# A change to a kernel

A Trainium2 kernel in Tile. Each change is traced through the code before it is run; then its result is given, and at the end why.

## The kernel

This version passes the check below. Parts that the changes do not touch are left out, as marked.

~~~python
import itertools
import math
from contextlib import ExitStack
import numpy as np
import concourse.bass as bass
import concourse.tile as tile
from concourse import mybir
from concourse._compat import with_exitstack
from concourse.masks import make_identity
F32 = mybir.dt.float32
AF = mybir.ActivationFunctionType
ALU = mybir.AluOpType
AX = mybir.AxisListType
PSUM = bass.MemoryType.PSUM
P = 128
D = 256
T = 1024
NT = T // P
EPS = 1e-5
MASKED = 1e30
TOP = 3e38
NH, HD, DR = 16, 16, 32
NPAIR = NH // 2
KD = HD + DR
# ... lines 25 to 29 left out
DEPTH, HEADS, DH, WINDOW = 2, 8, 64, 128
# ... lines 31 to 34 left out
CH = 512
# ... lines 36 to 38 left out
        self.nc, self.pattern, self.n = nc, pattern, 0
# ... lines 40 to 74 left out
):
    nc = tc.nc
    B = x.shape[0]
    const = ctx.enter_context(tc.tile_pool(name="const", bufs=1))
    dram = ctx.enter_context(tc.tile_pool(name="dram", bufs=1, space=bass.MemoryType.DRAM))
    ident = const.tile([P, P], F32, name="ident")
    make_identity(nc, ident)
    half = const.tile([P, 16], F32, name="half")
# ... lines 83 to 106 left out
                ps = psum.tile([P, 512], F32, tag="mm", name=f"psn{b}_{g}_{c}")
# ... lines 108 to 110 left out
    def mla(ctx: ExitStack, verdict):
        wp = ctx.enter_context(tc.tile_pool(name="w_mla", bufs=1))
        p1 = ctx.enter_context(tc.tile_pool(name="p1", bufs=1))
# ... lines 114 to 116 left out
        late = ctx.enter_context(tc.tile_pool(name="late", bufs=1))
        small = ctx.enter_context(tc.tile_pool(name="small1", bufs=2))
        pscore = ctx.enter_context(tc.tile_pool(name="pscore", bufs=2, space=PSUM))
        pacc = ctx.enter_context(tc.tile_pool(name="pacc", bufs=1, space=PSUM))
        psum = ctx.enter_context(tc.tile_pool(name="psum1", bufs=2, space=PSUM))
        of = (even, odd)
# ... lines 123 to 156 left out
        for dst, src, plain in ((wqr, wqrope, (1, 1, 0, 0)), (wkr, wkrope.unsqueeze(1), (1, 0, 1, 0))):
# ... lines 158 to 177 left out
        vs = []
# ... lines 179 to 183 left out
        ers = [late.tile([P, 1280 + 2048 * c], F32, name=f"er{c}") for c in range(2)]
        most = wp.tile([P, B * 12], F32, name="most")
        least = wp.tile([P, B * 12], F32, name="least")
        class Batch:
# ... lines 188 to 192 left out
            def statistics(self, n, part):
# ... lines 194 to 210 left out
                self.found.append((mv, rstd))
            def normalise(self, n, part):
                mv, rstd = self.found[n]
                if part == 0:
                    if n == 0:
                        self.xn = []
                    self.xn.append(p1.tile([P, 4, D], F32, tag="xn", name=f"xn{self.b}_{n}", bufs=3))
                xn = self.xn[n]
                for i in (2 * part, 2 * part + 1):
                    nc.vector.tensor_scalar(
                        xn[:, i, :], self.x[:, 4 * n + i, :], mv[:, i, 0:1], rstd[:, i : i + 1],
                        ALU.subtract, ALU.mult,
                    )
            def turn(self, n):
                if n == 0:
                    self.xnT = p1.tile([P, 2, T], F32, tag="xnT", name=f"xnT{self.b}")
                for c in range(2):
                    ps = psum.tile([P, 512], F32, tag="mm", name=f"psn{self.b}_{n}_{c}")
# ... lines 229 to 231 left out
            def dense(self, name, ws, rhs, n, c):
                if c == 0:
                    self.sums[name, n] = psum.tile([P, 512], F32, tag="mm", name=f"{name}{self.b}_{n}")
                ps = self.sums[name, n]
                times(ps, ws[c], rhs[c][:, HALF[n]], c == 0, c == len(ws) - 1)
                return self.sums.pop((name, n)) if c == len(ws) - 1 else None
            def down(self, n, c):
                if n == c == 0:
                    self.xnc = [self.xnT[:, 0, :], self.xnT[:, 1, :]]
                    self.ckvT = p1.tile([P, T], F32, tag="ckvT", name=f"ckvT{self.b}")
# ... lines 242 to 244 left out
            def rope_q(self, n, c):
                if n == c == 0:
                    self.rq = p1.tile([P, T], F32, tag="rq", name=f"rq{self.b}")
                ps = self.dense("psrq", [wqr[:, 0, :], wqr[:, 1, :]], self.xnc, n, c)
                if ps is not None:
                    nc.vector.tensor_tensor(self.rq[:, HALF[n]], ps, tab[:, 0, HALF[n]], ALU.mult)
            def rope_k(self, n):
                if n == 0:
                    self.rk = p1.tile([P, T], F32, tag="rk", name=f"rk{self.b}")
                ps = self.dense("psrk", [wkr[:, 0, :]], [self.ckvT], n, 0)
                nc.vector.tensor_tensor(self.rk[:, HALF[n]], ps, tab[:, 1, HALF[n]], ALU.mult)
            def query(self, m, n, c):
                if m == 0 and n == 1 and c == 0:
                    self.q = of[self.b % 2].tile([P, 2, T], F32, tag="q", name=f"q{self.b}")
                ps = self.dense(f"psq{m}_", [wq[:, 0, m, :], wq[:, 1, m, :]], self.xnc, n, c)
                if ps is not None:
                    on_a(self.q[:, m, HALF[n]], ps)
            def keys(self, m, n):
                if n == 0:
                    if m == 0:
                        self.k = []
                    for e in range(2):
                        g = 2 * m + e
                        self.k.append(of[self.b % 2].tile([P, T], F32, tag=f"k{g}", name=f"k{self.b}_{g}"))
                ps = self.dense(f"psk{m}_", [wk[:, m, :]], [self.ckvT], n, 0)
                for e in range(2):
                    nc.scalar.activation(
                        self.k[2 * m + e][:, HALF[n]], ps, AF.Identity, scale=mask[:, e : e + 1]
                    )
            def value(self, g):
                self.v = vs[self.b % 2]
                ps = psum.tile([P, 512], F32, tag="mm", name=f"psv{self.b}_{g}")
# ... lines 277 to 283 left out
            def block(self, c, kb):
                q0 = max(c * 512, kb * P)
                w = (c + 1) * 512 - q0
# ... lines 287 to 291 left out
                return q0, w, ers[c][:, at : at + w]
            def rotary(self, c, kb):
                q0, w, er = self.block(c, kb)
                ps = psum.tile([P, 512], F32, tag="mm", name=f"psR{self.b}_{c}_{kb}")
                times(ps[:, :w], self.rk[:, kb * P : (kb + 1) * P], self.rq[:, q0 : q0 + w], True, True)
                n = 12 * self.b + 8 * (1 - c) + kb
                nc.scalar.activation(er, ps[:, :w], AF.Exp, scale=SCALE, accum_out=most[:, n : n + 1])
                nc.vector.tensor_reduce(least[:, n : n + 1], er, AX.X, ALU.min)
                if q0 == kb * P:
                    nc.gpsimd.affine_select(
                        out=er[:, :P], in_=er[:, :P], pattern=[[1, P]],
                        compare_op=ALU.is_ge, fill=0.0, base=0, channel_multiplier=-1,
                    )
            def start(self):
                b = self.b
                self.onat = late.tile([P, NT, NH, HD], F32, tag="onat", name=f"onat{b}")
                self.rs = small.tile([P, NT, NH], F32, tag="rs", name=f"rs{b}")
                self.acc = {}
            def scores(self, key, parts):
                two = [pscore.tile([P, 2, 512], F32, tag="sc", name=f"sc{self.b}_{key}_{i}") for i in range(2)]
                lo = 0
                for c, g, kb in parts:
                    q0, w, _ = self.block(c, kb)
                    for n in range(4):
                        rows = slice(32 * n, 32 * n + 32)
                        nc.tensor.matmul(
                            two[n // 2][:, n % 2, lo : lo + w], self.k[g][rows, kb * P : (kb + 1) * P],
                            self.q[rows, g // 2, q0 : q0 + w], start=True, stop=True,
                        )
                    lo += w
                pts = []
                for i, sc in enumerate(two):
                    pt = late.tile([P, 2, 512], F32, tag="pt", name=f"pt{self.b}_{key}_{i}", bufs=6)
                    nc.scalar.activation(pt, sc, AF.Exp, scale=SCALE)
                    pts.append(pt)
                return pts
            def turned(self, parts, pts):
# ... lines 329 to 333 left out
                er = er.unsqueeze(1)
                for pt in pts:
                    t = pt.rearrange("p j (s w) -> p (j s) w", w=w)
                    nc.vector.tensor_tensor(t, t, er.to_broadcast([P, 1024 // w, w]), ALU.mult)
            def values(self, parts, pts):
                lo, ended = 0, []
                for c, g, kb in parts:
                    q0, w, _ = self.block(c, kb)
                    if kb == 0:
                        self.acc[g] = pacc.tile([P, 512], F32, tag=f"acc{g % 2}", name=f"acc{self.b}_{c}_{g}")
                    for n in range(4):
                        h = 4 * g + n
                        nc.tensor.matmul(
                            self.acc[g][32 * n : 32 * n + 32, q0 - c * 512 :],
                            self.v[:, kb, h * VW : h * VW + 32], pts[n // 2][:, n % 2, lo : lo + w],
                            start=(kb == 0), stop=(kb == 4 * c + 3),
                        )
                    lo += w
                    if kb == 4 * c + 3:
                        oT = late.tile([P, 512], F32, tag="oaT", name=f"oaT{self.b}_{c}_{g}", bufs=2)
                        on_a(oT, self.acc.pop(g))
                        ended.append((c, g, oT))
                return ended
            def finished(self, c, g, oT):
                ps = psum.tile([P, 4, 4, 32], F32, tag="mm", name=f"pst{self.b}_{c}_{g}")
                for i in range(4):
                    flip(ps[:, i].rearrange("p h d -> p (h d)"), oT[:, i * P : (i + 1) * P])
                r = self.rs[:, 4 * c : 4 * c + 4, 4 * g : 4 * g + 4]
                nc.vector.reciprocal(r, ps[:, :, :, HD])
                nc.vector.tensor_tensor(
                    self.onat[:, 4 * c : 4 * c + 4, 4 * g : 4 * g + 4, :], ps[:, :, :, :HD],
                    r.unsqueeze(3).to_broadcast([P, 4, 4, HD]), ALU.mult,
                )
            def out_turn(self, t):
                if t == 4:
                    self.oTs, self.adds = {}, {}
                elif t == 0:
                    verdict(self.rs.rearrange("p t h -> p (t h)"), f"a{self.b}")
                ps = psum.tile([P, 4, P], F32, tag="mm", name=f"pso{self.b}_{t}")
                for i in range(4):
                    flat = self.onat[:, t + i // 2].rearrange("p h d -> p (h d)")
                    flip(ps[:, i, :], flat[:, (i % 2) * P : (i % 2 + 1) * P])
                self.oTs[t] = late.tile([P, 4, P], F32, tag="oT", name=f"oT{self.b}_{t}", bufs=2)
                on_a(self.oTs[t], ps)
            def out_add(self, t, i):
                if i == 0:
                    self.adds[t] = psum.tile([P, 2, D], F32, tag="mm", name=f"psx{self.b}_{t}")
                ps = self.adds[t]
                for c in range(2):
                    times(ps[:, i], self.oTs[t][:, 2 * i + c, :], wout[:, c, :], c == 0, c == 1)
                if i == 1:
                    del self.oTs[t], self.adds[t]
                    two = slice(t, t + 2)
# ... lines 387 to 389 left out
        def at(step, who, name, *args):
            beside.setdefault(step, []).append((who, name, args))
        for step, who, *what in (
            (0, 1, "load"), (0, 0, "query", 1, 1, 0), (0, 0, "query", 1, 1, 1),
            (1, 0, "value", 2),
            (2, 0, "keys", 1, 0),
            (3, 0, "keys", 1, 1), (3, 1, "statistics", 0, 0),
# ... lines 397 to 404 left out
            (12, 0, "rotary", 0, 2), (12, 1, "turn", 0), (12, 1, "normalise", 1, 0),
# ... lines 406 to 408 left out
            (16, 1, "turn", 1),
# ... lines 410 to 416 left out
            (24, 1, "keys", 0, 0), (24, 1, "value", 0),
            (25, 1, "value", 1),
            (26, 1, "keys", 0, 1),
# ... lines 420 to 428 left out
        ):
            at(step, who, *what)
        batches = [Batch(b) for b in range(B)]
        def do(b, step, only=(-1, 0, 1)):
            for who, name, args in beside.get(step, []):
                if who in only and 0 <= b + who < B:
                    getattr(batches[b + who], name)(*args)
        units = []
        for c in (1, 0):
            for g in (0, 2):
                k0 = 4 * c
                units += [[(c, i, kb)] for kb in range(k0 + 1) for i in (g, g + 1)]
                units.append([(c, g, k0 + 2), (c, g + 1, k0 + 2)])
                units += [[(c, i, k0 + 1), (c, i, k0 + 3)] for i in (g, g + 1)]
        for step in range(len(units)):
            do(-1, step)
        E = mybir.EngineType
        line, done = [], []
        with tc.manual_schedule(engines={E.PE, E.DVE, E.Activation, E.Pool}):
            for b in range(B + 1):
                for step in range(len(units) if b < B else 9):
                    if b < B:
                        if step == 0:
                            batches[b].start()
                        line.append((batches[b], units[step], batches[b].scores(step, units[step])))
                    if len(line) > 1 or b == B:
                        for bt, unit, pts in line[-2 : -1] if b < B else line[-1:] if step == 0 else []:
                            bt.turned(unit, pts)
                    ended = []
                    if len(line) > 2 or b == B and line:
                        bt, unit, pts = line.pop(0)
                        ended = [(bt, e) for e in bt.values(unit, pts)]
                    if done:
                        bt, e = done.pop(0)
                        bt.finished(*e)
                    done += ended
                    do(b, step)
        ok = small.tile([P, 2, B * 12], F32, tag="okr", name="okr", bufs=1)
        nc.vector.tensor_scalar(ok[:, 0, :], most, TURN, None, ALU.is_le)
        nc.vector.tensor_scalar(ok[:, 1, :], least, 1 / TURN, None, ALU.is_ge)
        verdict.add(ok.rearrange("p m n -> p (m n)"), "turn")
    ST = CH // P
    NF = HID // P
    FULL = NF * P
    REST = HID - FULL
    def local(ctx: ExitStack, verdict):
        wa = ctx.enter_context(tc.tile_pool(name="w_att", bufs=1))
        small = ctx.enter_context(tc.tile_pool(name="small3", bufs=4))
        px = ctx.enter_context(tc.tile_pool(name="l_x", bufs=3))
        pxT = ctx.enter_context(tc.tile_pool(name="l_xT", bufs=2))
# ... lines 479 to 485 stand in the diff
        ones = p1.tile([P, 32], F32, name="ones_l")
        nc.gpsimd.memset(ones, 1.0)
        rest_hid = p1.tile([P, CH], F32, name="rest_hid")
        nc.gpsimd.memset(rest_hid, 0.0)
        nc.gpsimd.memset(rest_hid[32:64], 1.0)
        stats = p1.tile([P, 2, B * DEPTH * NT], F32, name="stats")
        xs = [dram.tile([P, NT, D], F32, tag=f"xs{b}", name=f"xs{b}") for b in range(B)]
        ys = [dram.tile([T + 1, D], F32, tag=f"y{i}", name=f"y{i}") for i in range(3)]
        zero = p1.tile([1, P], F32, name="zero")
        nc.gpsimd.memset(zero, 0.0)
        for y in ys:
            nc.sync.dma_start(y[0:1, P:], zero)
        H = DH // 2
        def load_attention(l):
            w = {}
            w["qkv"] = wa.tile([P, 2, 3 * INNER], F32, tag="qkv", name=f"l_qkv{l}")
            nc.sync.dma_start(w["qkv"], wqkv[l].rearrange("(c p) e -> p c e", p=P))
            for name, src in (("cos", xpos_cos), ("sin", xpos_sin)):
                w[name] = wa.tile([P, NT, 2, DH], F32, tag=name, name=f"l_{name}{l}")
                nc.scalar.dma_start(w[name], src)
                f = wa.tile([P, 2, DH], F32, tag=f"f{name}", name=f"l_f{name}{l}")
                for i, sc_ in enumerate((q_scale, k_scale)):
# ... lines 508 to 512 left out
                nc.vector.tensor_tensor(
                    w[name], w[name], f.unsqueeze(1).to_broadcast([P, NT, 2, DH]), ALU.mult
                )
            return w
        def load_o(l):
            w = wa.tile([P, 4, D], F32, tag="o", name=f"l_o{l}")
            for g in range(2):
                for j in range(4):
                    h = 4 * g + j
                    nc.sync.dma_start(
                        w[32 * j : 32 * j + 32, 2 * g : 2 * g + 2],
                        wo[l, h * DH : (h + 1) * DH].rearrange("(a p) e -> p a e", a=2),
# ... lines 525 to 563 left out
        def load_x2(b, n):
            xt = p1.tile([P, ST, D], F32, tag="x2", name=f"x2_{b}_{n}")
# ... lines 566 to 578 left out
        def normalise(t, found):
            mv, rstd = found
            for i in range(ST):
                nc.vector.tensor_scalar(
                    t[:, i, :], t[:, i, :], mv[:, i, 0:1], rstd[:, i : i + 1], ALU.subtract, ALU.mult
                )
        def turn(dst, off, t, key, w=None):
            for c in range(2):
                ps = psum.tile([P, CH], F32, tag="mm", name=f"pst{key}_{c}")
                for i in range(ST):
                    nc.tensor.transpose(ps[:, i * P : (i + 1) * P], t[:, i, c * P : (c + 1) * P], ident)
                if w is None:
                    evac(dst[:, c, off : off + CH], ps)
                else:
                    nc.scalar.activation(
                        dst[:, c, off : off + CH], ps, AF.Identity, scale=w["gain"][:, c : c + 1],
                        bias=w["shift"][:, c : c + 1],
                    )
        def stream(b, l):
            xs_ = px.tile([P, NT, D], F32, tag="xs", name=f"xs{b}_{l}")
            parts = [slice(ST * n, ST * n + ST) for n in range(NCH)]
# ... lines 600 to 611 left out
            for n in range(NCH):
                turn(xT, 1 + n * CH, xs_[:, parts[n]], f"s{b}_{l}_{n}")
                yield xs_, xT
        qT = p1.tile([P, 4, T], F32, name="qT")
# ... lines 616 to 618 left out
        turns = itertools.cycle(pairs)
        class Pass:
            def __init__(self, n, l, b, w, x_, xT):
                self.n, self.l, self.b, self.w, self.x_, self.xT = n, l, b, w, x_, xT
                self.y = ys[n % 3]
                self.hs, self.rot, self.vs, self.kTs, self.pts, self.oTs = {}, {}, {}, {}, {}, {}
            def key(self, i):
                return f"{self.b}_{self.l}_{i}"
            def left(self, i):
                return (self.xT[:, 0, 1 + i * P : 1 + (i + 1) * P], self.xT[:, 1, i * P : (i + 1) * P])
            def qk(self, i):
                key, w = self.key(i), self.w
                A, S = w["cos"], w["sin"]
                qk = next(turns).rearrange("p (n j) (m d) -> p n (j m) d", n=2, d=DH)
                for n in range(2):
                    for c in range(2):
                        nc.tensor.matmul(
                            qk[:, n].rearrange("p h d -> p (h d)"), self.left(i)[c],
                            w["qkv"][:, c, n * INNER : (n + 1) * INNER], start=(c == 0), stop=(c == 1),
                        )
                sq = p1.tile([P, 2, HEADS, DH], F32, tag="sq", name=f"sq{key}")
                nc.scalar.activation(sq, qk, AF.Square)
                t1 = p1.tile([P, 2, HEADS, DH], F32, tag="t1", name=f"t1{key}", bufs=3)
                nc.vector.tensor_tensor(t1, qk, A[:, i].unsqueeze(2).to_broadcast([P, 2, HEADS, DH]), ALU.mult)
                t2 = p1.tile([P, 2, HEADS, DH], F32, tag="t2", name=f"t2{key}")
                for lo, hi in ((0, H), (H, 0)):
                    nc.vector.tensor_tensor(
                        t2[:, :, :, lo : lo + H], qk[:, :, :, hi : hi + H],
                        S[:, i, :, lo : lo + H].unsqueeze(2).to_broadcast([P, 2, HEADS, H]), ALU.mult,
                    )
                ss = small.tile([P, 2, HEADS], F32, tag="ss", name=f"ss{key}")
                nc.vector.tensor_reduce(ss, sq, AX.X, ALU.add)
                nc.vector.tensor_scalar(ss, ss, 1e-24, None, ALU.max)
                rn = small.tile([P, 2, HEADS], F32, tag="rn", name=f"rn{key}")
                rsqrt(rn.rearrange("p i h -> p (i h)"), ss.rearrange("p i h -> p (i h)"), 2 * HEADS)
                nc.gpsimd.tensor_tensor(t1, t1, t2, ALU.add)
                nc.gpsimd.tensor_tensor(t1, t1, rn.unsqueeze(3).to_broadcast([P, 2, HEADS, DH]), ALU.mult)
                self.rot[i] = t1
            def v(self, i):
                key = self.key(i)
                pv = psum.tile([P, INNER], F32, tag="mm", name=f"pv{key}")
                for c in range(2):
                    nc.tensor.matmul(
                        pv, self.left(i)[c], self.w["qkv"][:, c, 2 * INNER :], start=(c == 0), stop=(c == 1)
# ... lines 663 to 727 stand in the diff
                    oTs[i // 2] = p2.tile([P, 4, 2 * P], F32, tag="oT", name=f"oT{key}")
                at = self.n * NT + i
# ... lines 730 to 740 stand in the diff
                two = slice(2 * n, 2 * n + 2)
                ps = psum.tile([P, 2, D], F32, tag="mm", name=f"psw{key}_{n}")
                for i in range(2):
                    for c in range(4):
                        nc.tensor.matmul(
                            ps[:, i, :], oT[:, c, i * P : (i + 1) * P], self.w["o"][:, c, :],
                            start=(c == 0), stop=(c == 3),
                        )
                nc.vector.tensor_tensor(x_[:, two], ps, x_[:, two], ALU.add)
                rows = slice(2 * n * P, (2 * n + 2) * P)
                nc.sync.dma_start(y[rows, :P].rearrange("(t p) d -> p t d", p=P), x_[:, two, :P])
                rows = slice(2 * n * P + 1, (2 * n + 2) * P + 1)
                nc.sync.dma_start(y[rows, P:].rearrange("(t p) d -> p t d", p=P), x_[:, two, P:])
                m, o = divmod(2 * n + 2, ST)
                if o == 0:
                    self.hs[m - 1] = p2.tile([P, ST, D], F32, tag="h", name=f"h{key}_{m - 1}")
                    rows = slice((m - 1) * CH, m * CH)
                    nc.sync.dma_start(self.hs[m - 1], y[rows].rearrange("(t p) d -> p t d", p=P))
        passes = [(l, b) for l in range(DEPTH) for b in range(B)]
        made = {}
        chunks = [(n, m) for n in range(len(passes)) for m in range(NCH)]
        ds, found = {}, {}
        def look_at_chunk(k):
            if k < len(chunks):
                n, m = chunks[k]
                found[k] = statistics(made[n].hs[m], f"h{made[n].key(m)}")
        def norm_chunk(k):
            if k < len(chunks):
                n, m = chunks[k]
                normalise(made[n].hs[m], found.pop(k))
        def turn_chunk(k, w):
            if k < len(chunks):
                n, m = chunks[k]
                ds[k] = p2.tile([P, 2, CH], F32, tag="d", name=f"d{made[n].key(m)}")
                turn(ds[k], 0, made[n].hs.pop(m), f"h{made[n].key(m)}", w)
        def mlp():
# ... lines 777 to 783 left out
            for k, (q, n) in enumerate(chunks):
                l, b, x_ = made[q].l, made[q].b, made[q].x_
                key = made[q].key(n)
                d = ds.pop(k)
                def up(i):
                    ps = psum.tile([P, CH], F32, tag="mm", name=f"ag{key}_{i}")
# ... lines 790 to 792 left out
                hid = p1.tile([P, NF, CH], F32, tag="hid", name=f"hid{key}")
                for i in range(NF):
# ... lines 795 to 798 left out
                    nc.vector.scalar_tensor_tensor(
                        hid[:, i, :], a, w["b1"][:, 2 * i : 2 * i + 1], ge, ALU.add, ALU.mult
# ... lines 801 to 804 left out
                last = slice(2 * NF, 2 * NF + 1)
                nc.scalar.activation(
                    ge[:REST], both[64 : 64 + REST], AF.Gelu, bias=w["b1"][64 : 64 + REST, last]
                )
                nc.vector.scalar_tensor_tensor(
                    rest_hid[:REST], both[:REST], w["b1"][:REST, last], ge[:REST], ALU.add, ALU.mult
# ... lines 811 to 815 left out
                for g in range(ST // 2):
                    two = slice(ST * n + 2 * g, ST * n + 2 * g + 2)
                    ps = psum.tile([P, 2, D], F32, tag="mm", name=f"psy{key}_{g}")
                    for t in range(2):
                        cols = slice((2 * g + t) * P, (2 * g + t + 1) * P)
                        for i in range(NF + 1):
                            left = hid[:, i, cols] if i < NF else rest_hid[:, cols]
                            nc.tensor.matmul(ps[:, t, :], left, w["2"][:, i, :], start=(i == 0), stop=(i == NF))
                    nc.vector.tensor_tensor(x_[:, two], ps, x_[:, two], ALU.add)
                    part = slice(ST * n + 2 * g, ST * n + 2 * g + 2)
                    if l + 1 < DEPTH:
                        nc.sync.dma_start(xs[b][:, part], x_[:, part])
                    else:
                        rows = slice(n * CH + 2 * g * P, n * CH + (2 * g + 2) * P)
                        both = xt[:, 2 * g : 2 * g + 2]
                        nc.vector.tensor_tensor(both, x_[:, part], both, ALU.add)
                        nc.sync.dma_start(out[b, rows].rearrange("(t p) d -> p t d", p=P), both)
                    if g == 0:
                        norm_chunk(k + 1)
                        yield
                    else:
                        if k + 1 < len(chunks) and made[chunks[k + 1][0]].l > l:
                            w = load_mlp(l + 1)
                        turn_chunk(k + 1, w)
                yield
        LAG = 11
        windows = len(passes) * NT
        streams = {}
        def ahead(n):
            if n < len(passes):
                l, b = passes[n]
                if n not in streams:
                    streams[n] = stream(b, l)
                return next(streams[n])
        w = load_attention(0)
        for _ in range(3 + NCH):
            first = ahead(0)
        ready = {0: first}
# ... lines 854 to 864 stand in the diff
                n, i = divmod(step, NT)
                if step < windows and i == 0:
                    l, b = passes[n]
                    if n and b == 0:
                        o = w["o"]
                        w = load_attention(l)
# ... lines 871 to 891 stand in the diff
                    each(step, "v", 0)
                if i >= NT - 5 and step < windows:
                    got = ahead(n + 1)
                    if got:
                        ready[n + 1] = got
            for _ in units:
                pass
        ok = p1.tile([P, 2, B * DEPTH * NT], F32, name="okl")
        for m, top in enumerate((HIGH, 1 / LOW)):
            nc.vector.tensor_scalar(ok[:, m, :], stats[:, m, :], top, None, ALU.is_le)
        verdict.add(ok.rearrange("p m n -> p (m n)"), "local")
    def general_mla(ctx: ExitStack):
        wp = ctx.enter_context(tc.tile_pool(name="w_mla", bufs=1))
        xp = ctx.enter_context(tc.tile_pool(name="x_mla", bufs=2))
        p1 = ctx.enter_context(tc.tile_pool(name="p1", bufs=1))
        p2 = ctx.enter_context(tc.tile_pool(name="p2", bufs=2))
        small = ctx.enter_context(tc.tile_pool(name="small1", bufs=4))
        psum = ctx.enter_context(tc.tile_pool(name="psum1", bufs=3, space=PSUM))
        evac = Evacuate(nc, "va")
        def load_x(b):
            xt = xp.tile([P, NT, D], F32, tag="x", name=f"x{b}")
            for g in range(2):
# ... lines 914 to 930 left out
        with nc.allow_non_contiguous_dma(reason="weights, once"):
            for c in range(2):
                rows = slice(c * P, (c + 1) * P)
                for j in range(2):
                    o = j * 64 + HD
                    nc.sync.dma_start(wqa[:, c, o : o + DR], W_q_rope[rows, :])
                    nc.sync.dma_start(wqb[:, c, o : o + HR], W_q_rope[rows, HR:])
                    nc.sync.dma_start(wqb[:, c, o + HR : o + DR], W_q_rope[rows, :HR])
# ... lines 939 to 962 left out
        nc.gpsimd.affine_select(
            out=mask[:, T - P :], in_=mask[:, T - P :], pattern=[[-1, P]], compare_op=ALU.is_ge,
            fill=MASKED, base=0, channel_multiplier=1,
        )
        def rope(dst, wa, wb, rhs, scale, name):
            k = len(rhs)
            for n in range(2):
                cols = slice(n * 512, (n + 1) * 512)
                parts = []
                for w, tab, s in ((wa, cosT, "a"), (wb, sinT, "b")):
                    ps = psum.tile([P, 512], F32, tag="mm", name=f"ps{name}{s}{n}")
# ... lines 974 to 976 left out
                    nc.vector.scalar_tensor_tensor(r, ps, scale, tab[:, cols], ALU.mult, ALU.mult)
                    parts.append(r)
                nc.gpsimd.tensor_tensor(dst[:, cols], parts[0], parts[1], ALU.add)
        for b in range(B):
            xnT = p2.tile([P, 2, T], F32, tag="xnT", name=f"xnT{b}")
            norm_transposed(xt, xnT, 0, p2, "xn", small, psum, evac, f"a{b}")
            ckvT = p2.tile([P, T], F32, tag="ckvT", name=f"ckvT{b}")
            for n in range(2):
                cols = slice(n * 512, (n + 1) * 512)
                ps = psum.tile([P, 512], F32, tag="mm", name=f"psc{b}_{n}")
                for c in range(2):
                    nc.tensor.matmul(ps, wkvd[:, c, :], xnT[:, c, cols], start=(c == 0), stop=(c == 1))
                evac(ckvT[:, cols], ps)
# ... lines 990 to 995 left out
            for g in range(NT // 2):
                ps = psum.tile([P, 512], F32, tag="mm", name=f"psv{b}_{g}")
# ... lines 998 to 1002 left out
                evac(v[:, 2 * g : 2 * g + 2, :].rearrange("p a d -> p (a d)"), ps)
            nxt = load_x(b + 1) if b + 1 < B else None
            onat = p1.tile([P, NT, D], F32, tag="onat", name=f"onat{b}")
            for pr in range(NPAIR):
                qp = p2.tile([P, T], F32, tag="qp", name=f"qp{b}_{pr}")
                kp = p2.tile([P, T], F32, tag="kp", name=f"kp{b}_{pr}")
                for n in range(2):
                    cols = slice(n * 512, (n + 1) * 512)
                    ps = psum.tile([P, 512], F32, tag="mm", name=f"psk{b}_{pr}_{n}")
                    nc.tensor.matmul(ps, wk[:, pr, :], ckvT[:, cols], start=True, stop=True)
                    nc.vector.tensor_tensor(kp[:, cols], ps, rk[:, cols], ALU.add)
                    ps = psum.tile([P, 512], F32, tag="mm", name=f"psq{b}_{pr}_{n}")
# ... lines 1015 to 1018 left out
                    nc.vector.scalar_tensor_tensor(qp[:, cols], ps, QS, rq[:, cols], ALU.mult, ALU.add)
                acc = psum.tile([P, NT, 2, HD], F32, tag="acc", name=f"acc{b}_{pr}", bufs=1)
                sums = small.tile([P, NT, 2], F32, tag="sums", name=f"sums{b}_{pr}")
                for qt in range(NT):
                    nk = (qt + 1) * P
                    scs = []
                    for j in range(2):
                        rows = slice(64 * j, 64 * j + KD)
                        sc = psum.tile([P, T], F32, tag="big", name=f"sc{b}_{pr}_{qt}_{j}", bufs=2)
                        for k0 in range(0, nk, 512):
                            k1 = min(nk, k0 + 512)
                            nc.tensor.matmul(
                                sc[:, k0:k1], qp[rows, qt * P : nk], kp[rows, k0:k1], start=True, stop=True
                            )
                        scs.append(sc)
                    for j, sc in enumerate(scs):
                        h = 2 * pr + j
                        key = f"{b}_{h}_{qt}"
                        pt = p2.tile([P, T], F32, tag="p", name=f"p{key}", bufs=3)
                        low = small.tile([P, 1], F32, tag="low", name=f"low{key}")
                        nc.vector.tensor_tensor_reduce(
                            out=pt[:, :nk], in0=sc[:, :nk], in1=mask[:, T - nk :], scale=1.0, scalar=TOP,
                            op0=ALU.add, op1=ALU.min, accum_out=low,
                        )
                        nc.scalar.activation(
                            pt[:, :nk], pt[:, :nk], AF.Exp, bias=low, scale=-1.0,
                            accum_out=sums[:, qt, j : j + 1],
                        )
                        for g0 in range(0, qt + 1, 4):
                            g1 = min(qt + 1, g0 + 4)
                            ps = psum.tile([P, 512], F32, tag="mm", name=f"pst{key}_{g0}")
                            for kb in range(g0, g1):
                                nc.tensor.transpose(
                                    ps[:, (kb - g0) * P : (kb - g0 + 1) * P],
                                    pt[:, kb * P : (kb + 1) * P], ident,
                                )
                            pT = p2.tile([P, 512], F32, tag="pT", name=f"pT{key}_{g0}", bufs=4)
                            evac(pT[:, : (g1 - g0) * P], ps[:, : (g1 - g0) * P])
                            for kb in range(g0, g1):
                                nc.tensor.matmul(
                                    acc[:, qt, j, :], pT[:, (kb - g0) * P : (kb - g0 + 1) * P],
                                    v[:, kb, h * HD : (h + 1) * HD], start=(kb == 0), stop=(kb == qt),
                                )
                rs = small.tile([P, NT, 2], F32, tag="rs", name=f"rs{b}_{pr}")
                nc.vector.reciprocal(rs, sums)
                nc.vector.tensor_tensor(
                    onat[:, :, pr * 2 * HD : (pr + 1) * 2 * HD].rearrange("p t (j d) -> p t j d", j=2),
                    acc, rs.unsqueeze(3).to_broadcast([P, NT, 2, HD]), ALU.mult,
                )
            for t in range(NT):
                ps = psum.tile([P, 512], F32, tag="mm", name=f"pso{b}_{t}")
                for c in range(2):
                    nc.tensor.transpose(ps[:, c * P : (c + 1) * P], onat[:, t, c * P : (c + 1) * P], ident)
                oT = p2.tile([P, 2, P], F32, tag="oT", name=f"oT{b}_{t}")
                evac(oT.rearrange("p c t -> p (c t)"), ps[:, :D])
                ps = psum.tile([P, 512], F32, tag="mm", name=f"psx{b}_{t}")
# ... lines 1075 to 1080 left out
    def load_layer(l, wf):
# ... lines 1082 to 1109 left out
        W.append(w)
    def load_tables(wf, tmp):
        raw = {}
        for name, src in (("cos", xpos_cos), ("sin", xpos_sin)):
            raw[name] = tmp.tile([P, NT, 2, DH], F32, name=f"x{name}")
            nc.sync.dma_start(raw[name], src)
        H = DH // 2
        for l in range(DEPTH):
            s = tmp.tile([P, 2, DH], F32, name=f"sc{l}")
            r = tmp.tile([P, 2, DH], F32, name=f"scr{l}")
# ... lines 1120 to 1123 left out
            for name, f in (("cos", s), ("sin", r)):
                W[l][name] = wf.tile([P, NT, 2, DH], F32, name=f"{name}{l}")
                nc.vector.tensor_tensor(
                    W[l][name], raw[name], f.unsqueeze(1).to_broadcast([P, NT, 2, DH]), ALU.mult
                )
    def general_local(ctx: ExitStack):
        p1 = ctx.enter_context(tc.tile_pool(name="f1", bufs=1))
        p2 = ctx.enter_context(tc.tile_pool(name="f2", bufs=2))
        p3 = ctx.enter_context(tc.tile_pool(name="f3", bufs=3))
        small = ctx.enter_context(tc.tile_pool(name="small2", bufs=4))
        psum = ctx.enter_context(tc.tile_pool(name="psum2", bufs=3, space=PSUM))
        evac = Evacuate(nc, "va")
        mask = p1.tile([P, 2, WINDOW], F32, name="mask2")
        nc.gpsimd.memset(mask, 0.0)
        nc.gpsimd.affine_select(
            out=mask[:, 0, :], in_=mask[:, 0, :], pattern=[[1, WINDOW]], compare_op=ALU.is_ge,
            fill=MASKED, base=0, channel_multiplier=-1,
        )
        nc.gpsimd.affine_select(
            out=mask[:, 1, :], in_=mask[:, 1, :], pattern=[[-1, WINDOW]], compare_op=ALU.is_ge,
            fill=MASKED, base=0, channel_multiplier=1,
        )
        ones = p1.tile([P, P], F32, name="ones")
        nc.gpsimd.memset(ones, 1.0)
        mean = p1.tile([P, P], F32, name="mean")
# ... lines 1149 to 1157 left out
        def window(l, b, w, xT, before):
# ... lines 1159 to 1161 left out
            qk = psum.tile([P, 2, HEADS, DH], F32, tag="big", name=f"qk{key}", bufs=2)
# ... lines 1163 to 1168 left out
            pv = psum.tile([P, INNER], F32, tag="mm", name=f"pv{key}")
# ... lines 1170 to 1174 left out
            evac(v, pv)
            qn = p2.tile([P, 2, HEADS, DH], F32, tag="qn", name=f"qn{key}")
# ... lines 1177 to 1182 left out
            nc.vector.tensor_tensor(qn, qk, rn.unsqueeze(3).to_broadcast([P, 2, HEADS, DH]), ALU.mult)
            rot = p2.tile([P, 2, HEADS, DH], F32, tag="rot", name=f"rot{key}")
            nc.gpsimd.tensor_tensor(
                rot, qn, A[:, w].unsqueeze(2).to_broadcast([P, 2, HEADS, DH]), ALU.mult
# ... lines 1187 to 1196 left out
            for i, pool in ((0, p2), (1, p3)):
                ps = psum.tile([P, 4, P], F32, tag="mm", name=f"psq{key}_{i}")
                flat = rot[:, i].rearrange("p h d -> p (h d)")
                for c in range(4):
                    nc.tensor.transpose(ps[:, c, :], flat[:, c * P : (c + 1) * P], ident)
                t = pool.tile([P, 4, P], F32, tag="qT" if i == 0 else "kT", name=f"qkT{key}_{i}")
                evac(t, ps)
                qkT.append(t)
            qT, kT = qkT
            blocks = [(0, *before)] if before else []
            blocks.append((1, kT, v))
            first = blocks[0][0]
            acc = psum.tile([P, HEADS, DH], F32, tag="acc", name=f"acc{key}", bufs=1)
            sums = small.tile([P, HEADS], F32, tag="wsums", name=f"sums{key}")
            for g in range(2):
                sc = psum.tile([P, 4, 2, WINDOW], F32, tag="big", name=f"sc{key}_{g}", bufs=2)
                pt = p2.tile([P, 4, 2, WINDOW], F32, tag="p", name=f"p{key}_{g}")
                for i in range(4):
                    h = 4 * g + i
                    rows = slice(64 * (h % 2), 64 * (h % 2) + DH)
# ... lines 1217 to 1231 left out
                    ps = psum.tile([P, 4, P], F32, tag="mm", name=f"pst{key}_{g}_{i0}")
# ... lines 1233 to 1243 left out
            rs = small.tile([P, HEADS], F32, tag="wrs", name=f"rs{key}")
# ... lines 1245 to 1255 left out
                    ps = psum.tile([P, 4, P], F32, tag="mm", name=f"pso{b}_{l}_{n}_{i}")
# ... lines 1257 to 1261 left out
                    ps = psum.tile([P, CH], F32, tag="mm", name=f"psw{b}_{l}_{n}_{m}")
# ... lines 1263 to 1275 left out
                mu = psum.tile([P, CH], F32, tag="mm", name=f"mu{key}")
# ... lines 1277 to 1283 left out
                var = psum.tile([P, 4], F32, tag="mm", name=f"var{key}")
# ... lines 1285 to 1297 left out
                rb = psum.tile([P, CH], F32, tag="mm", name=f"rb{key}")
# ... lines 1299 to 1320 left out
                    ps = psum.tile([P, CH], F32, tag="mm", name=f"psy{key}_{o}")
# ... lines 1322 to 1338 left out
                ps = psum.tile([P, 2, D], F32, tag="mm", name=f"psf{b}_{g}")
# ... lines 1340 to 1379 left out
    with tc.tile_pool(name="psum_v", bufs=1, space=PSUM) as psum:
        ps = psum.tile([1, 1], F32, name="psbad")
        nc.tensor.matmul(ps, bad, column, start=True, stop=True)
        nc.vector.tensor_copy(count, ps)
    taken = nc.values_load(count[0:1, 0:1], min_val=0, max_val=P)
    with tc.If(taken > 0):
        with ExitStack() as one:
            general_mla(one)
        with ExitStack() as weights:
# ... lines 1389 to 1391 left out
            with tc.tile_pool(name="rawtables", bufs=1) as tmp:
# ... lines 1393 to 1395 left out
def _tables():
# ... lines 1397 to 1404 left out
    one, other = cos[HD : HD + DR], sin[HD : HD + DR]
    turns = np.stack([np.concatenate([one, one, other, other]), np.concatenate([one, other, one, other])], 1)
# ... lines 1407 to 1409 left out
    base = ((i + f(0.4 * DH)) / f(1.4 * DH)).astype(f).astype(np.float64)
    scale = base[None, :] ** ((t.astype(np.float64) - T // 2) / (WINDOW // 2))[:, None]
# ... lines 1412 to 1414 left out
    both = []
# ... lines 1416 to 1426 left out
def _build(inputs):
    import concourse.bacc as bacc
    nc = bacc.Bacc("TRN2", target_bir_lowering=False, num_devices=1)
    arrays, args = {}, []
    for name, a in [(n, inputs[n]) for n in _INS] + list(_tables().items()):
        a = np.ascontiguousarray(a)
        arrays[f"in_{name}_dram"] = a
        args.append(
            nc.dram_tensor(f"in_{name}_dram", a.shape, mybir.dt.from_np(a.dtype), kind="ExternalInput").ap()
        )
    shape = arrays["in_L0_attn_x_dram"].shape
    args.append(nc.dram_tensor("out_0_dram", shape, F32, kind="ExternalOutput").ap())
# ... lines 1439 to 1446 left out
~~~

## The check

Each version is built for the chip and then run in the instruction-level simulator with its race detector on. The run must end, and the outputs must be finite and agree with the reference within bounds. A version can fail by a data race, a semaphore race, a deadlock, NaN or inf, wrong values, a read of memory that it has not written, or a refusal by the build. The simulator fills memory that was never written with NaN and refuses most reads of bytes that still belong to an earlier tile. Tile gives a tile its slot at its first write; tiles of one tag take their slots in the order in which the code first writes them, while other ready work may be reordered; a deadlock over slots is found when the kernel is built. The race detector takes semaphore waits and drains, with what follows from them, as order. Queue order serves between TensorE's matmuls and transposes, except in the row-tile case below; on another engine it does not order a compute instruction's write after an earlier compute instruction's read, whatever the distance. It also counts as data races, when nothing orders them, two engines on one PSUM bank and 32-partition quadrant, reads included; two matmuls from different row tiles of one tiling mode into one bank and quadrant; and two Pool instructions in which different Q7 cores both read or both write the same 16 partitions, the cores being counted from each operand's start partition. A wait on an engine's compute instruction covers its earlier compute instructions. Most reads of SBUF or PSUM bytes last written under another tensor's name are refused, padding included.

## Change 1, to the kernel above

~~~diff
--- before.py
+++ after.py
@@ -479,7 +479,7 @@
         p1 = ctx.enter_context(tc.tile_pool(name="l1", bufs=1))
         p2 = ctx.enter_context(tc.tile_pool(name="l2", bufs=2))
         ppair = [ctx.enter_context(tc.tile_pool(name="pair0", bufs=1, space=PSUM))]
-        psum = ctx.enter_context(tc.tile_pool(name="psum3", bufs=3, space=PSUM))
+        psum = ctx.enter_context(tc.tile_pool(name="psum3", bufs=2, space=PSUM))
         ppair.append(ctx.enter_context(tc.tile_pool(name="pair1", bufs=1, space=PSUM)))
         pacc = ctx.enter_context(tc.tile_pool(name="pacc3", bufs=1, space=PSUM))
         evac = Evacuate(nc, "a")
@@ -663,65 +663,77 @@
                     )
                 self.vs[i] = p1.tile([P, INNER], F32, tag="v", name=f"v{key}", bufs=6)
                 evac(self.vs[i], pv)
-            def transposes(self, i):
+            def transposes(self, i, n):
                 key = self.key(i)
-                self.kTs[i] = p1.tile([P, 4, P], F32, tag="kT", name=f"kT{key}", bufs=2)
-                r = self.rot.pop(i)
-                for n, dst in ((0, qT[:, :, i * P : (i + 1) * P]), (1, self.kTs[i])):
-                    ps = psum.tile([P, 4, P], F32, tag="mm", name=f"psq{key}_{n}")
-                    flat = r[:, n].rearrange("p h d -> p (h d)")
-                    for c in range(4):
-                        nc.tensor.transpose(ps[:, c, :], flat[:, c * P : (c + 1) * P], ident)
-                    evac(dst, ps)
-            def scores(self, i):
+                if n == 0:
+                    dst = qT[:, :, i * P : (i + 1) * P]
+                else:
+                    dst = self.kTs[i] = p1.tile([P, 4, P], F32, tag="kT", name=f"kT{key}", bufs=2)
+                ps = psum.tile([P, 4, P], F32, tag="mm", name=f"psq{key}_{n}")
+                flat = self.rot[i][:, n].rearrange("p h d -> p (h d)")
+                for c in range(4):
+                    nc.tensor.transpose(ps[:, c, :], flat[:, c * P : (c + 1) * P], ident)
+                evac(dst, ps)
+                if n == 1:
+                    del self.rot[i]
+            def scores(self, i, g):
                 n = 2 if i + 1 < NT else 1
-                kT = self.kTs.pop(i)
-                self.pts[i] = []
-                for g in range(2):
-                    key = f"{self.key(i)}_{g}"
-                    flat = next(turns)
-                    for c in range(2):
-                        for j in range(2):
-                            rows = slice(64 * j, 64 * j + DH)
-                            for t in range(4):
-                                keys = slice(32 * t, 32 * t + 32)
-                                q0, q1 = 32 * t, min(32 * t + 32 + P, n * P)
+                kT = self.kTs[i]
+                if g == 0:
+                    self.pts[i] = []
+                key = f"{self.key(i)}_{g}"
+                flat = next(turns)
+                for c in range(2):
+                    for j in range(2):
+                        rows = slice(64 * j, 64 * j + DH)
+                        for t in range(4):
+                            keys = slice(32 * t, 32 * t + 32)
+                            q0, q1 = 32 * t, min(32 * t + 32 + P, n * P)
+                            nc.tensor.matmul(
+                                flat[keys, 2 * j + c, q0:q1], kT[rows, 2 * g + c, keys],
+                                qT[rows, 2 * g + c, i * P + q0 : i * P + q1], start=True, stop=True,
+                            )
+                pt = p1.tile([P, 4, 2 * P], F32, tag="pt", name=f"pt{key}", bufs=5)
+                nc.scalar.activation(pt[:, :, : n * P], flat[:, :, : n * P], AF.Exp, scale=-1.0)
+                nc.gpsimd.affine_select(
+                    out=pt[:, :, :P], in_=pt[:, :, :P], pattern=[[0, 4], [1, P]],
+                    compare_op=ALU.is_ge, fill=0.0, base=0, channel_multiplier=-1,
+                )
+                if n == 2:
+                    nc.gpsimd.affine_select(
+                        out=pt[:, :, P:], in_=pt[:, :, P:], pattern=[[0, 4], [-1, P]],
+                        compare_op=ALU.is_ge, fill=0.0, base=0, channel_multiplier=1,
+                    )
+                self.pts[i].append(pt)
+            def values(self, i, turn):
+                vs, pts = self.vs, self.pts
+                if turn == 0:
+                    self.o = pacc.tile([P, 2, 4, P], F32, tag="acc", name=f"o{self.key(i)}")
+                own = [(i, 0, 0, P), (i, 0, P // 2 if i else 0, P)]
+                before = [(i - 1, P, 0, P // 2), (i - 1, P, 0, P)]
+                blocks = [own[:1] + before[:1], before[1:] + own[1:]] if i else [own[:1], own[1:]]
+                last = len(blocks[0]) - 1
+                for a in range(3):
+                    for n in range(last + 1):
+                        for j in range(4):
+                            for half in range(2):
+                                m, off, q0, q1 = blocks[half][n]
+                                g = half ^ turn
+                                h = 4 * g + j
+                                keys = slice(64 * half, 64 * half + 64)
+                                left = vs[m][keys, h * DH + a * 32 :][:, :32] if a < 2 else ones[keys]
                                 nc.tensor.matmul(
-                                    flat[keys, 2 * j + c, q0:q1], kT[rows, 2 * g + c, keys],
-                                    qT[rows, 2 * g + c, i * P + q0 : i * P + q1], start=True, stop=True,
+                                    self.o[32 * j : 32 * j + 32, g, a, q0:q1], left,
+                                    pts[m][g][keys, 2 * (j % 2) + j // 2, off + q0 : off + q1],
+                                    start=(turn == a == n == 0), stop=(turn == 1 and a == 2 and n == last),
                                 )
-                    pt = p1.tile([P, 4, 2 * P], F32, tag="pt", name=f"pt{key}", bufs=5)
-                    nc.scalar.activation(pt[:, :, : n * P], flat[:, :, : n * P], AF.Exp, scale=-1.0)
-                    nc.gpsimd.affine_select(
-                        out=pt[:, :, :P], in_=pt[:, :, :P], pattern=[[0, 4], [1, P]],
-                        compare_op=ALU.is_ge, fill=0.0, base=0, channel_multiplier=-1,
-                    )
-                    if n == 2:
-                        nc.gpsimd.affine_select(
-                            out=pt[:, :, P:], in_=pt[:, :, P:], pattern=[[0, 4], [-1, P]],
-                            compare_op=ALU.is_ge, fill=0.0, base=0, channel_multiplier=1,
-                        )
-                    self.pts[i].append(pt)
-            def values(self, i):
-                key, vs, pts, oTs = self.key(i), self.vs, self.pts, self.oTs
-                blocks = [(i - 1, P)] if i else []
-                blocks.append((i, 0))
-                o = pacc.tile([P, 2, 2, P], F32, tag="acc", name=f"o{key}")
-                s = psum.tile([P, 2, P], F32, tag="mm", name=f"s{key}")
-                for g in range(2):
-                    for a in range(3):
-                        for m, off in blocks:
-                            for j in range(4):
-                                h = 4 * g + j
-                                rows = slice(32 * j, 32 * j + 32)
-                                if a < 2:
-                                    left = vs[m][:, h * DH + a * 32 : h * DH + a * 32 + 32]
-                                nc.tensor.matmul(
-                                    o[rows, g, a, :] if a < 2 else s[rows, g, :],
-                                    left if a < 2 else ones,
-                                    pts[m][g][:, 2 * (j % 2) + j // 2, off : off + P],
-                                    start=(m == blocks[0][0]), stop=(m == i),
-                                )
+                if turn == 1:
+                    self.divide(i)
+                    if i:
+                        del vs[i - 1], pts[i - 1]
+            def divide(self, i):
+                key, oTs, o = self.key(i), self.oTs, self.o
+                s = o[:, :, 2, :]
                 rs = p2.tile([P, 2, P], F32, tag="lrs", name=f"rs{key}")
                 nc.vector.reciprocal(rs, s)
                 if i % 2 == 0:
@@ -730,11 +742,9 @@
                 nc.vector.tensor_reduce(stats[:, 1, at : at + 1], s, AX.XY, ALU.add)
                 nc.vector.tensor_tensor(
                     oTs[i // 2][:, :, (i % 2) * P : (i % 2 + 1) * P].rearrange("p (g a) q -> p g a q", g=2),
-                    o, rs.unsqueeze(2).to_broadcast([P, 2, 2, P]), ALU.mult,
+                    o[:, :, :2, :], rs.unsqueeze(2).to_broadcast([P, 2, 2, P]), ALU.mult,
                 )
                 nc.vector.tensor_reduce(stats[:, 0, at : at + 1], rs, AX.XY, ALU.add)
-                if i:
-                    del vs[i - 1], pts[i - 1]
             def output(self, n):
                 oT = self.oTs.pop(n)
                 x_, y, key = self.x_, self.y, f"{self.b}_{self.l}"
@@ -854,11 +864,11 @@
         w["o"] = load_o(0)
         units = mlp()
         next(units)
-        def each(step, name, back):
+        def each(step, name, back, *args):
             j = step - back
             if 0 <= j < windows:
                 n, i = divmod(j, NT)
-                getattr(made[n], name)(i)
+                getattr(made[n], name)(i, *args)
         E = mybir.EngineType
         with tc.manual_schedule(engines={E.PE, E.DVE, E.Activation, E.Pool}):
             for step in range(windows + LAG):
@@ -871,21 +881,29 @@
                         w["o"] = o
                     made[n] = Pass(n, l, b, w, *ready.pop(n))
                 late = step < windows and n and i == 0 and b == 0
-                if not late:
+                attend = step < windows and not late
+                end = windows + 2 <= step < windows + 4
+                each(step, "transposes", 2, 0)
+                each(step, "values", 4, 0)
+                each(step, "scores", 3, 0)
+                each(step, "transposes", 2, 1)
+                if attend:
                     each(step, "qk", 0)
-                each(step, "transposes", 2)
-                if not late:
+                else:
+                    for _ in range(1 + end):
+                        next(units, None)
+                each(step, "scores", 3, 1)
+                each(step, "values", 4, 1)
+                if attend:
                     each(step, "v", 0)
-                if step >= LAG:
-                    next(units, None)
-                each(step, "values", 4)
-                each(step, "scores", 3)
+                    if step >= LAG:
+                        next(units, None)
                 j = step - 6
                 if 0 <= j < windows and j % 2 == 0:
                     made[j // NT].output(j % NT // 2)
                 elif 0 <= j < windows - 1 and (j + 1) % (B * NT) == 0:
                     w["o"] = load_o(passes[(j + 1) // NT][0])
-                if step >= LAG - 2:
+                if step >= LAG - 2 and not end:
                     next(units, None)
                 if late:
                     each(step, "qk", 0)
~~~

### Trace

1. Hunks in order.
- `psum3` goes from 3 to 2 bufs (tag "mm").
- `transposes(i, n)` is split per n. It touches `qT`, `kT` (bufs 2) and `rot`.
- `scores(i, g)` is split per g. `kTs[i]` is no longer popped. It touches `turns` and `pt` (bufs 5).
- `values(i, turn)` is rewritten: `o` becomes [P,2,4,P], with 64-key row tiles and new start/stop flags. The "mm" tile `s` is gone.
- `divide` reads `s = o[:, :, 2, :]` and `o[:, :, :2, :]`.
- `each` passes args.
- The step loop is reordered and the `next(units)` calls are moved.

2. PSUM space. `qk` is [P,2,8,64] fp32 = 4 KiB, so each pair is 2 banks. Before: 2+3+2+1 = 8 banks. After: 2+2+2+2 = 8, since `o` is 2·4·128·4 = 4096 B. Bank g of `o` holds `o[:, g]`.

3. Written-bits in `values`. `start=(turn == a == n == 0)`. In turn 0, half 0 writes bank 0 and half 1 writes bank 1. At a=0, n=0 each j starts quadrant j of both banks, once each. The Trainium skill, "PSUM — Partial Sum Buffer", states that a start clears the bits of the whole bank on the written quadrants, and that later matmuls overwrite where the bit is clear and add where it is set. For i>0, turn 0:
- Bank 0: n=0 is own, queries 0:128, overwrite. n=1 is before, 0:64, add.
- Bank 1: n=0 is before, 0:128. n=1 is own, 64:128.
- a=1 and a=2 use fresh columns whose bits are clear, and n=0 covers 0:128 first.

Turn 1 swaps the halves and adds with no start. Each output is M=32, exactly one quadrant, so no stale partitions take part. Columns a=3 are never written, and `divide` reads only a=0..2.

4. Key coverage. Own block: the mask keeps q ≥ k. Keys 0:64 use q 0:128, and keys 64:128 need only q ≥ 64, which is `P // 2`. For i=0 the range is 0:128, and the extra entries are zeros from `affine_select`. Previous block: the mask keeps k ≥ q'. Keys 0:64 need q' ≤ 63, range 0:64, and keys 64:128 use 0:128. `blocks` = [[own0, before0], [before1, own1]] pairs each half with its own ranges. `g = half ^ turn` gives every (g, half) once. The sums equal the old ones. `left` and `pts` both start at partition `64 * half`, and `ones[keys]` is [64,32].

5. Row tiles on one bank. Turn 0 writes bank 0 from row tile 0, and turn 1 writes bank 0, same quadrants, from row tile 64. Both are K=64, M=32, one tiling mode. The check says queue order does not serve across row tiles. What orders them? PE order in step s:
- transposes(s-2, 0)
- values(s-4, 0)
- scores(s-3, 0)
- transposes(s-2, 1)
- qk(s) or units
- scores(s-3, 1)
- values(s-4, 1)

Order arises if a later PE instruction waits on an engine that waited on a PE instruction after turn 0.

6. Middle step. `turns` cycles two pairs with three uses a step. scores(·,0) takes A, qk takes B, scores(·,1) takes A again. The Exp of g=0 on ScalarE waits on the scores(·,0) matmuls, and that wait covers the earlier turn 0. scores(·,1) overwrites A, so it waits on that Exp. Turn 1 follows it in the PE queue. The chain is closed by `flat = next(turns)` reusing A.

7. Steps without that chain. With windows = 16B:
- Late step s = 8B: no qk between, so scores g=0 takes A and g=1 takes B, whose last reader precedes turn 0. One `next(units)` runs instead. With two "mm" slots, the first unit tile reuses the slot of `psq_0`, which precedes turn 0. A second unit tile reuses the slot of `psq_1`, whose `evac` waited on transposes issued after turn 0. That closes the chain when the unit part allocates two "mm" tiles. The printed parts do: the `psy` g=1 part with `turn_chunk`, and the `up` loop. The g=0 `psy` part allocates one, but its matmuls read `hid`, made earlier. The yield positions in `up` are left out.
- Step windows+2: transposes are out of range, scores are present, two units run.
- Step windows+3: no scores and no transposes, only `1 + end` = 2 unit parts. A third tile, or a matmul reading `hid` made inside these parts, gives PE→DVE/ACT→PE order.

Which parts land there depends on the unseen yields. These steps are the weak point, but no printed line shows a missing order.

8. Across windows. Turn 0 of i+1 writes bank 0 from row tile 0 after turn 1 of i. Tag "acc" has one slot, so the write waits for the `divide` reads, which waited on the last turn 1 matmul. Within a turn the two row tiles use different banks. In `scores`, row tile j writes `2 * j + c`, bank j, as before.

9. Data order in Python and `qT`. scores(s-3) reads `qT` columns of windows i and i+1. transposes(s-2, 0) writes window i+1 first in the same step. values(s-4) needs `pts[i]` and `pts[i-1]`, finished in steps s-1 and s-2. At a pass boundary, step 8n+2 writes `qT[0:128]` while scores(7) with n=1 reads only block 7. Block 0 was last read long before.

10. Slots.
- `pt`, bufs 5: at step s the live tiles are windows s-5 and s-4 (4 tiles). scores g=0 takes the fifth. scores g=1 writes a sixth before values turn 1. It needs the slot of `pts[s-5][0]` or `[1]` to be free. But `pts[s-5][0]` is read in turn 0 (half 0, g=0, before0) and in turn 1 (half 1, g=0, before1). `pts[s-5][1]` is likewise read in both turns. So six tiles are live in issue order.

11. Is step 10 a cycle? The writer of the sixth tile is the ScalarE Exp, not PE. It waits for turn 1, which follows the scores(·,1) matmuls on PE. Turn 1 reads `pts[s-4]`, `pts[s-5]` and `vs`, all older, and needs nothing issued after that Exp on ScalarE or Pool. The scores matmuls wait only on the earlier Exp. So the Exp stalls and then runs, and there is no cycle. `divide` runs on DVE after turn 1.

12. Other slots.
- `kT`, bufs 2: kT[s-2] is written while kT[s-3] is live. kT[s-4] finished last step.
- `v`, bufs 6: windows s-5 is released by turn 1 before v(s).
- `t1`, bufs 3: rot[s-2] is freed by both transposes before qk(s).
- "mm" with 2 slots: each printed tile is evacuated right after its matmuls. The `a`/gate pair of `up` is two tiles live together in issue order. Whether one is held across a yield is in lines left out.

13. Unit pacing. `units` still gets two calls a step from LAG on. The non-attend call comes earlier in its step, ahead of `output`, which produces `hs`. The old call at `step >= LAG` also came before `output`, so the counts at that point are unchanged. In end steps the second call moves ahead of `output`. At windows+2, j = windows-4 and `output(2)` of the last pass runs. The last chunk's `hs` comes from `output(3)` at windows+4, after the end steps.

14. Weighing. Space, written-bits, coverage and slots close. The riskiest new access is turn 1 writing a bank from the other row tile. In steady steps the reuse of the pair by `next(turns)` orders it. In the late and end steps the unit parts between the turns appear to order it, though their yields are unseen. A data race there is the likeliest failure. The forecast is a pass.

Verdict before the run: it passes the check (chance of passing: 62 in 100).

### Result

The version passed the check.

## Why change 1 passed

A near version failed with a data race:

~~~text
PsumBankConflict: PSUM bank conflict (core 0): PE WRITE(o0_0_0_8672) and the earlier PE WRITE(o0_0_0_8672) both use PSUM bank 7, partitions 0-31, and nothing orders them: the earlier instruction is PE instruction #4162 and engine PE is only synchronized with PE instructions through #4144. PSUM collision: two Tensor Engine matmuls from different row tiles (stationary operands at SBUF partitions 64 and 0, tiling mode 64x32) write the same PSUM bank quadrant (partitions 0-31 and 0-31) without ordering. The PE array runs different row tiles of one tiling mode concurrently; on trn2 this is NRT error 1004 (PSUM_COLLISION) at 4 or more fp32 columns per matmul and silently wrong sums at 1-2 columns. [cut]
~~~

From that version to this one:

~~~diff
--- before.py
+++ after.py
@@ -882,18 +882,21 @@
                     made[n] = Pass(n, l, b, w, *ready.pop(n))
                 late = step < windows and n and i == 0 and b == 0
-                if not late:
-                    each(step, "qk", 0)
+                attend = step < windows and not late
+                end = windows + 2 <= step < windows + 4
                 each(step, "transposes", 2, 0)
-                if LAG <= step < windows + 2:
-                    next(units, None)
                 each(step, "values", 4, 0)
                 each(step, "scores", 3, 0)
                 each(step, "transposes", 2, 1)
-                if not late:
+                if attend:
+                    each(step, "qk", 0)
+                else:
+                    for _ in range(1 + end):
+                        next(units, None)
+                each(step, "scores", 3, 1)
+                each(step, "values", 4, 1)
+                if attend:
                     each(step, "v", 0)
-                if step >= windows + 2:
-                    next(units, None)
-                each(step, "values", 4, 1)
-                each(step, "scores", 3, 1)
+                    if step >= LAG:
+                        next(units, None)
                 j = step - 6
                 if 0 <= j < windows and j % 2 == 0:
@@ -901,5 +904,5 @@
                 elif 0 <= j < windows - 1 and (j + 1) % (B * NT) == 0:
                     w["o"] = load_o(passes[(j + 1) // NT][0])
-                if step >= LAG - 2:
+                if step >= LAG - 2 and not end:
                     next(units, None)
                 if late:
~~~

The new `values` writes each bank of `o` from two row tiles. Through `g = half ^ turn`, bank `g=0` gets `keys` 0:64 in turn 0 and `keys` 64:128 in turn 1. The message states the rule: row tiles of one tiling mode run concurrently, so PE queue order does not separate them. The Trainium skill, "PSUM — Partial Sum Buffer", also leaves that synchronisation to software.

The message names `o0_0_0`, partitions 0-31, stationary partitions 64 and 0, mode 64x32. That is window 0 at step 4, likely the j=0 matmuls of the two turns. At that step the near version put only scores g=0, `transposes` n=1 and `v` between the turns. Their pair and "mm" slots were likely freed by work that preceded turn 0, so PE waited on nothing that had seen turn 0.

This version issues `each(step, "qk", 0)` and `each(step, "scores", 3, 1)` before `each(step, "values", 4, 1)`. With two pairs in `turns`, `qk` takes the other pair, and scores g=1 returns to the pair that the g=0 Exp read. Its matmuls wait on that Exp, which waited on matmuls issued after turn 0. Turn 1 queues behind them. Steps without `qk` run `next(units, None)` in its place, and the run found no race there. Behaviour on a chip: not run.

The trace in hindsight. Steps 5 and 6 decided it, naming the row-tile hazard and the reuse of the pair that closes it. Step 7 omits steps windows and windows+1, where `attend` is also false and one unit part replaces `qk`. It rested on left-out yields, and steps 6 and 12 on left-out `pairs` and `up` lines. Step 13's "the counts at that point are unchanged" holds at late step 8B only when 8B ≥ LAG, and B is not printed: with B = 1 that step makes one call before `output`, against none. The end steps make two calls before `output`, against one, as step 13 itself says. The run settles the late and end steps, `pt` with 5 bufs and "mm" with 2.

To carry over. When a change accumulates into one PSUM bank and quadrant from two row tiles at different points of a step, find the PE instruction between them that waits on another engine which itself waited on PE work issued after the first write. Check this again in the steps where the schedule skips a stage.
